# A change to a kernel

A Trainium2 kernel in Tile for eight cores. Each change is traced through the code before it is run; then its result is given, and at the end why.

## The inputs

From the reference program:

~~~python
kernel_name = 'mk_adj_resnorm_d4_adj_r2_5f2e8d'
~~~

The reference program's inputs, by name, type and shape, before any split over the cores:

~~~text
x: bfloat16 [4096, 128]
adj: bfloat16 [4096, 4096]
L0_gnn_v_node_feats: bfloat16 [4096, 128]
L0_gnn_uv_W1: bfloat16 [128, 128]
L0_gnn_uv_b1: bfloat16 [128]
L0_gnn_uv_W2: bfloat16 [128, 128]
L0_gnn_uv_b2: bfloat16 [128]
L0_gnn_uv_W3: bfloat16 [128, 128]
L0_gnn_uv_b3: bfloat16 [128]
L0_gnn_vu_W1: bfloat16 [128, 128]
L0_gnn_vu_b1: bfloat16 [128]
L0_gnn_vu_W2: bfloat16 [128, 128]
L0_gnn_vu_b2: bfloat16 [128]
L0_gnn_vu_W3: bfloat16 [128, 128]
L0_gnn_vu_b3: bfloat16 [128]
L1_gnn_t: bfloat16 [1]
L1_gnn_alpha: bfloat16 [1]
L1_gnn_W: bfloat16 [128, 128]
L1_gnn_b: bfloat16 [128]
L2_gnn_W: bfloat16 [128, 256]
L2_gnn_b: bfloat16 [128]
L3_gnn_W1: bfloat16 [128, 128]
L3_gnn_f1: bfloat16 [4096]
L3_gnn_W2: bfloat16 [128, 128]
L3_gnn_f2: bfloat16 [4096]
~~~

## The kernel

This version passes the check below.

~~~python
from concourse import bass, mybir
from concourse.masks import make_identity
ROWS = ("core_a", "core_b", "hbm")
def input_shard_spec():
    return {
        "adj": (ROWS, None),
        "L3_gnn_f1": (ROWS,),
        "L3_gnn_f2": (ROWS,),
    }
class Task:
    def __init__(self, eng, dur, deps, fn, prio):
        self.eng, self.dur, self.deps, self.fn, self.prio = eng, dur, deps, fn, prio
        self.start = None
class Plan:
    LAT = {
        ("pe", "act"): 0.20, ("pe", "dve"): 0.20, ("pe", "pe"): 0.0,
        ("act", "pe"): 0.15, ("dve", "pe"): 0.15,
        ("act", "dve"): 0.15, ("dve", "act"): 0.15, ("act", "act"): 0.0, ("dve", "dve"): 0.06,
        ("act", "pool"): 0.10, ("dve", "pool"): 0.10,
        ("pool", "pe"): 1.35, ("pool", "sp"): 1.35,
    }
    def __init__(self):
        self.tasks = []
    def add(self, eng, dur, deps, fn, prio=0.0, at=0.0):
        t = Task(eng, dur, [d for d in deps if d is not None], fn, prio)
        t.at = at
        self.tasks.append(t)
        return t
    def schedule(self):
        users = {}
        left = {}
        for t in self.tasks:
            left[t] = len(t.deps)
            for d in t.deps:
                users.setdefault(d, []).append(t)
        avail = {}
        free = {}
        def ready(t):
            r = t.at
            for d in t.deps:
                r = max(r, d.start + d.dur + self.LAT.get((d.eng, t.eng), 0.1))
            return r
        for t in self.tasks:
            if not left[t]:
                avail.setdefault(t.eng, []).append((ready(t), t))
        order = []
        while len(order) < len(self.tasks):
            best = None
            for e, lst in avail.items():
                if not lst:
                    continue
                f = free.get(e, 0.0)
                s = max(f, min(r for r, _ in lst))
                r, t = min(((r, t) for r, t in lst if r <= s), key=lambda a: (a[1].prio, a[0]))
                if best is None or s < best[0]:
                    best = (s, e, r, t)
            s, e, r, t = best
            avail[e].remove((r, t))
            t.start = s
            free[e] = s + t.dur
            order.append(t)
            for u in users.get(t, ()):
                left[u] -= 1
                if not left[u]:
                    avail.setdefault(u.eng, []).append((ready(u), u))
        return order
    def fill(self, order, eng, items, t_end):
        busy = sorted((t.start, t.start + t.dur) for t in order if t.eng == eng)
        cur, placed, items = 0.0, [], list(items)
        for b0, b1 in busy + [(t_end, t_end)]:
            while items:
                dur, nb, fn = items[0]
                s = max(cur, nb)
                if s + dur + 0.1 > b0:
                    break
                t = Task(eng, dur, [], fn, 0)
                t.start = s
                placed.append(t)
                cur = s + dur
                items.pop(0)
            cur = max(cur, b1)
        return placed, items
def kernel(tc, ins, outs):
    nc = tc.nc
    bf = mybir.dt.bfloat16
    f32 = mybir.dt.float32
    AF = mybir.ActivationFunctionType
    ALU = mybir.AluOpType
    X = mybir.AxisListType.X
    out = outs[0]
    NS = 10
    with (
        tc.sbuf_pool(name="const", bufs=1) as cp,
        tc.sbuf_pool(name="work", bufs=4) as wp,
        tc.psum_pool(name="acc", bufs=1) as ap,
        tc.psum_pool(name="small", bufs=4) as sp,
    ):
        anat = [cp.tile([128, 4, 512], bf, name=f"anat{j}") for j in range(8)]
        at = cp.tile([128, 32, 512], bf, name="at")
        xs = cp.tile([128, 8, 512], bf, name="xs")
        every = [[cp.tile([128, 8, 128], bf, name=f"ev{k}_{t}") for t in range(4)] for k in range(NS)]
        fin = [cp.tile([128, 8, 2, 128], bf, name=f"fin{t}") for t in range(2)]
        junk = cp.tile([128, 512], bf, name="junk")
        nc.vector.memset(junk[:], 0.0)
        jp = sp.tile([128, 512], f32, name="ps", tag="ps")
        for _ in range(8):
            nc.tensor.matmul(jp[:], junk[:, 0:128], junk[:], start=True, stop=True)
        ident = cp.tile([128, 128], bf, name="ident")
        make_identity(nc, ident[:])
        pid = nc.gpsimd.partition_id()
        adjv = ins["adj"][:, :].rearrange("(p t) c -> p t c", t=4)
        xv = ins["x"][:, :].rearrange("(j p t) f -> p j (t f)", p=128, t=4)
        for j in range(8):
            nc.sync.dma_start(out=anat[j][:], in_=adjv[:, :, j * 512 : j * 512 + 512])
            if j % 2 == 0:
                nc.sync.dma_start(out=xs[:, j : j + 2, :], in_=xv[:, j : j + 2, :])
        wt = {}
        def load_w(n, eng):
            w = ins[n]
            wt[n] = cp.tile([128, w.shape[1]], bf, name=n)
            eng.dma_start(out=wt[n][:], in_=w[:, :])
        bnames = ["L0_gnn_uv_b1", "L0_gnn_uv_b2", "L0_gnn_uv_b3", "L0_gnn_vu_b1", "L0_gnn_vu_b2", "L0_gnn_vu_b3"]
        braw = cp.tile([128, 8], bf, name="braw")
        bia = cp.tile([128, 8], f32, name="bia")
        nc.vector.memset(braw[:], 0.0)
        load_w("L0_gnn_uv_W1", nc.gpsimd)
        for i, n in enumerate(bnames):
            if i < 3:
                nc.gpsimd.dma_start(out=braw[:, i : i + 1], in_=ins[n][:].rearrange("(p o) -> p o", o=1))
        load_w("L0_gnn_uv_W2", nc.gpsimd)
        load_w("L0_gnn_uv_W3", nc.gpsimd)
        load_w("L0_gnn_vu_W1", nc.gpsimd)
        for i, n in enumerate(bnames):
            if i >= 3:
                nc.gpsimd.dma_start(out=braw[:, i : i + 1], in_=ins[n][:].rearrange("(p o) -> p o", o=1))
        bcol = {n: i for i, n in enumerate(bnames)}
        for n in ("L0_gnn_vu_W2", "L0_gnn_vu_W3", "L1_gnn_W", "L2_gnn_W", "L3_gnn_W1", "L3_gnn_W2"):
            load_w(n, nc.sync)
        ones = cp.tile([1, 128], bf, name="ones")
        nc.vector.memset(ones[:], 1.0)
        eps = cp.tile([128, 1], f32, name="eps")
        nc.vector.memset(eps[:], 1e-5)
        warm = cp.tile([128, 1], f32, name="warm")
        nc.scalar.activation(warm[:], eps[:], AF.Sqrt)
        brow3 = cp.tile([1, 128], bf, name="brow3")
        nc.sync.dma_start(out=brow3[:], in_=ins["L0_gnn_uv_b3"][:].rearrange("(o f) -> o f", o=1))
        brow_l2 = cp.tile([1, 128], bf, name="brow_l2")
        nc.sync.dma_start(out=brow_l2[:], in_=ins["L2_gnn_b"][:].rearrange("(o f) -> o f", o=1))
        b1raw = cp.tile([128, 128], bf, name="b1raw")
        nc.sync.dma_start(out=b1raw[:], in_=ins["L1_gnn_b"][:].partition_broadcast(128))
        fraw = cp.tile([128, 2, 4], bf, name="fraw")
        nc.sync.dma_start(out=fraw[:, 0, :], in_=ins["L3_gnn_f1"][:].rearrange("(p t) -> p t", t=4))
        nc.sync.dma_start(out=fraw[:, 1, :], in_=ins["L3_gnn_f2"][:].rearrange("(p t) -> p t", t=4))
        ff = cp.tile([128, 2, 4], f32, name="ff")
        alraw = cp.tile([128, 1], bf, name="alraw")
        nc.sync.dma_start(out=alraw[:], in_=ins["L1_gnn_alpha"][:].partition_broadcast(128))
        al = cp.tile([128, 2], f32, name="al")
        xoraw = cp.tile([128, 512], bf, name="xoraw")
        nc.gpsimd.dma_start(
            out=xoraw[:], in_=ins["x"][bass.ds(pid * 512, 512), :].rearrange("(p t) f -> p (t f)", t=4)
        )
        x1 = [cp.tile([128, 128], f32, name=f"x1_{t}") for t in range(4)]
        x2 = [cp.tile([128, 128], f32, name=f"x2_{t}") for t in range(4)]
        x3 = [cp.tile([128, 128], f32, name=f"x3_{t}") for t in range(4)]
        x1b = [cp.tile([128, 128], bf, name=f"x1b_{t}") for t in range(4)]
        x2b = [cp.tile([128, 128], bf, name=f"x2b_{t}") for t in range(4)]
        x3b = [cp.tile([128, 128], bf, name=f"x3b_{t}") for t in range(4)]
        x1T = [cp.tile([128, 128], f32, name=f"x1T_{t}") for t in range(4)]
        x2T = [cp.tile([128, 128], bf, name=f"x2T_{t}") for t in range(4)]
        inv = cp.tile([128, 4], f32, name="inv")
        rparts = cp.tile([128, 4, 8], f32, name="rparts")
        w1T = cp.tile([128, 128], bf, name="w1T")
        wsT = cp.tile([128, 128], bf, name="wsT")
        wnT = cp.tile([128, 128], bf, name="wnT")
        deg = cp.tile([128, 4], f32, name="deg")
        msk = cp.tile([128, 4], f32, name="msk")
        P = Plan()
        accs = {}
        boxes = {}
        def acc_of(step, o):
            if (step, o) not in accs:
                accs[step, o] = ap.tile([128, 128], f32, name=f"acc{o}", tag=f"acc{o}")
            return accs[step, o]
        def sm(key, dt=f32, shape=(128, 128)):
            if key not in boxes:
                boxes[key] = sp.tile(list(shape), dt, name="ps", tag="ps")
            return boxes[key]
        def wk(key, tag, dt):
            if key not in boxes:
                boxes[key] = wp.tile([128, 128], dt, name=tag, tag=tag)
            return boxes[key]
        ACT_B, ACT_N, DVE_P, DVE_S = 0.25, 0.16, 0.26, 0.20
        MM = 0.067
        CH = -1.0
        with tc.collective(
            replica_groups=[list(range(8))],
            shared_outs=[e[:] for k in range(NS) for e in every[k]] + [f[:] for f in fin],
            sems=4 * NS + 4,
        ) as cc:
            nuse = {}
            def send(k, t, mine, dep):
                def fn():
                    s = cc.sems[4 * k + t]
                    dst = every[k][t][:] if k < NS else fin[t // 2][:, :, t % 2, :]
                    inc = cc.remote_dma_broadcast_einops(dst, mine()[:], remote_sem=s, repeat="R p f -> S p R f")
                    cc.wait_inc(s, inc, acquire=[dst])
                return P.add("pool", 0.05, [dep], fn)
            def mm(key, pairs, deps, n=128):
                def fn():
                    ps = sm(key)
                    for i, (a, b) in enumerate(pairs):
                        nc.tensor.matmul(ps[:], a(), b(), start=(i == 0), stop=(i == len(pairs) - 1))
                return P.add("pe", MM * len(pairs), deps, fn, CH)
            def lrelu(key, src, bname, dep):
                c = bcol[bname]
                def f1():
                    nc.scalar.activation(
                        wk((key, "t"), "lt", bf)[:], src()[:], AF.Identity, bias=bia[:, c : c + 1]
                    )
                def f2():
                    t = boxes[key, "t"]
                    nc.vector.scalar_tensor_tensor(
                        wk((key, "h"), "lh", bf)[:], t[:], 0.01, t[:], op0=ALU.mult, op1=ALU.max
                    )
                a = P.add("act", ACT_B, [dep], f1, CH)
                b = P.add("dve", DVE_S, [a], f2, CH)
                return (lambda: boxes[key, "h"][:]), a, b
            def W(n, lo=0, hi=128):
                return lambda: wt[n][:, lo:hi]
            def mlp_mid(key, src, tag, dep):
                h, ev, d = lrelu((key, 1), src, f"L0_gnn_{tag}_b1", dep)
                m = mm((key, "z2"), [(W(f"L0_gnn_{tag}_W2"), h)], [d])
                h, _, d = lrelu((key, 2), lambda: boxes[key, "z2"], f"L0_gnn_{tag}_b2", m)
                return h, ev, d
            def mlp_send(key, src, tag, nxt, k, t, dep):
                h, ev, d = mlp_mid(key, src, tag, dep)
                m = mm((key, "z3"), [(W(f"L0_gnn_{tag}_W3"), h)], [d])
                h, _, d = lrelu((key, 3), lambda: boxes[key, "z3"], f"L0_gnn_{tag}_b3", m)
                m = mm((key, "p"), [(h, W(f"L0_gnn_{nxt}_W1"))], [d])
                c = P.add(
                    "act", ACT_N, [m],
                    lambda: nc.scalar.copy(wk((key, "m"), "mine", bf)[:], boxes[key, "p"][:]), CH,
                )
                return ev, send(k, t, lambda: boxes[key, "m"], c)
            def ln(key, y, dst_bf, dst_f32, dep):
                st = lambda: boxes[key, "st"]
                mv = lambda: boxes[key, "mv"]
                rs = lambda: boxes[key, "rs"]
                def f1():
                    boxes[key, "st"] = wp.tile([128, 6], f32, name="st", tag="st")
                    boxes[key, "mv"] = wp.tile([128, 2], f32, name="mv", tag="mv")
                    boxes[key, "rs"] = wp.tile([128, 1], f32, name="rs", tag="rs")
                    nc.vector.bn_stats(st()[:], y()[:])
                a = P.add("dve", 0.2, [dep], f1, CH)
                a = P.add("dve", 0.08, [a], lambda: nc.vector.bn_aggr(mv()[:], st()[:]), CH)
                a = P.add(
                    "act", 0.19, [a],
                    lambda: nc.scalar.activation(rs()[:], mv()[:, 1:2], AF.Sqrt, bias=eps[:, 0:1]), CH,
                )
                a = P.add("dve", 0.09, [a], lambda: nc.vector.reciprocal(rs()[:], rs()[:]), CH)
                def norm(dst):
                    nc.vector.tensor_scalar(
                        dst()[:], y()[:], mv()[:, 0:1], rs()[:, 0:1], op0=ALU.subtract, op1=ALU.mult
                    )
                a = P.add("dve", 0.26, [a], lambda: norm(dst_bf), CH)
                if dst_f32 is not None:
                    P.add("dve", 0.26, [a], lambda: norm(dst_f32), 0.5)
                return a
            def transpose_to(key, dst, src, dep, scale=None, prio=0.5):
                def f1():
                    nc.tensor.transpose(sm((key, "tr"), bf)[:], src(), ident[:])
                def f2():
                    ps = boxes[key, "tr"]
                    if scale is None:
                        nc.scalar.copy(dst, ps[:])
                    else:
                        nc.scalar.activation(dst, ps[:], AF.Copy, scale=scale)
                a = P.add("pe", MM, [dep], f1, prio)
                return P.add("act", ACT_B, [a], f2, prio)
            def post(step, t, dep):
                key = (step, t)
                src = lambda: accs[step, t]
                z = lambda: boxes[key, "z"][:]
                p2 = lambda: boxes[key, "p2"]
                def zcopy(fn=None):
                    return P.add(
                        "act", ACT_N, [dep],
                        fn or (lambda: nc.scalar.copy(wk((key, "z"), "z", bf)[:], src()[:])), CH,
                    )
                if step == 1:
                    e = zcopy()
                    m = mm((key, "p2"), [(W("L0_gnn_uv_W1"), z)], [e])
                    _, s = mlp_send(key, p2, "uv", "vu", 0, t, m)
                    return e, s
                if step in (2, 4):
                    return mlp_send(key, src, "vu", "uv", step - 1, t, dep)
                if step == 3:
                    return mlp_send(key, src, "uv", "vu", 2, t, dep)
                if step == 5:
                    h, e, d = mlp_mid(key, src, "uv", dep)
                    m = mm((key, "p2"), [(lambda: ones[:], lambda: brow3[:]), (h, W("L0_gnn_uv_W3"))], [d])
                    a = P.add(
                        "act", ACT_N, [m],
                        lambda: nc.scalar.activation(wk((key, "r"), "rr", f32)[:], p2()[:], AF.Relu, scale=0.99), CH,
                    )
                    a = P.add(
                        "dve", DVE_P, [a],
                        lambda: nc.vector.scalar_tensor_tensor(
                            wk((key, "q"), "qq", f32)[:], p2()[:], 0.01, boxes[key, "r"][:],
                            op0=ALU.mult, op1=ALU.add,
                        ), CH,
                    )
                    a = P.add(
                        "dve", DVE_S, [a],
                        lambda: nc.vector.tensor_add(
                            wk((key, "y"), "y", f32)[:], boxes[key, "q"][:], xoraw[:, t * 128 : t * 128 + 128]
                        ), CH,
                    )
                    a = ln(key, lambda: boxes[key, "y"], lambda: x1b[t], lambda: x1[t], a)
                    s = send(4, t, lambda: x1b[t], a)
                    transpose_to((key, "T"), x1T[t][:], lambda: x1b[t][:], a, scale=al[:, 1:2])
                    return e, s
                if step == 6:
                    e = P.add(
                        "dve", DVE_P, [dep],
                        lambda: nc.vector.scalar_tensor_tensor(
                            wk((key, "z"), "z", bf)[:], src()[:], al[:, 0:1], x1T[t][:], op0=ALU.mult, op1=ALU.add
                        ), CH,
                    )
                    m = mm((key, "p2"), [(z, lambda: w1T[:])], [e])
                    a = P.add(
                        "dve", DVE_P, [m],
                        lambda: nc.vector.scalar_tensor_tensor(
                            wk((key, "q"), "qq", f32)[:], p2()[:], inv[:, t : t + 1], b1raw[:],
                            op0=ALU.mult, op1=ALU.add,
                        ), CH,
                    )
                    a = P.add(
                        "dve", DVE_S, [a],
                        lambda: nc.vector.scalar_tensor_tensor(
                            wk((key, "y"), "y", f32)[:], boxes[key, "q"][:], 0.0, x1[t][:], op0=ALU.max, op1=ALU.add
                        ), CH,
                    )
                    a = ln(key, lambda: boxes[key, "y"], lambda: x2b[t], lambda: x2[t], a)
                    s = send(5, t, lambda: x2b[t], a)
                    transpose_to((key, "T"), x2T[t][:], lambda: x2b[t][:], a)
                    return e, s
                if step == 7:
                    e = zcopy()
                    m = mm(
                        (key, "p2"),
                        [
                            (lambda: ones[:], lambda: brow_l2[:]),
                            (lambda: x2T[t][:], lambda: wsT[:]),
                            (z, lambda: wnT[:]),
                        ],
                        [e],
                    )
                    a = P.add(
                        "dve", DVE_P, [m],
                        lambda: nc.vector.tensor_add(wk((key, "y"), "y", f32)[:], p2()[:], x2[t][:]), CH,
                    )
                    a = ln(key, lambda: boxes[key, "y"], lambda: x3b[t], lambda: x3[t], a)
                    return e, send(6, t, lambda: x3b[t], a)
                if step in (8, 9):
                    if step == 8:
                        e = zcopy()
                        wn = "L3_gnn_W1"
                        fin_fn = lambda: nc.scalar.activation(
                            wk((key, "m"), "mine", bf)[:], p2()[:], AF.Copy, scale=ff[:, 0, t : t + 1]
                        )
                    else:
                        e = zcopy(lambda: nc.scalar.activation(wk((key, "z"), "z", bf)[:], src()[:], AF.Relu))
                        wn = "L3_gnn_W2"
                        fin_fn = lambda: nc.scalar.copy(wk((key, "m"), "mine", bf)[:], p2()[:])
                    m = mm((key, "p2"), [(z, W(wn))], [e])
                    a = P.add("act", ACT_B, [m], fin_fn, CH)
                    return e, send(step - 1, t, lambda: boxes[key, "m"], a)
                if step == 10:
                    e = P.add(
                        "act", ACT_B, [dep],
                        lambda: nc.scalar.activation(
                            wk((key, "m"), "mine", bf)[:], src()[:], AF.Copy, scale=ff[:, 1, t : t + 1]
                        ), CH,
                    )
                    return e, send(9, t, lambda: boxes[key, "m"], e)
                e = P.add(
                    "dve", DVE_P, [dep],
                    lambda: nc.vector.tensor_add(wk((key, "y"), "y", f32)[:], src()[:], x3[t][:]), CH,
                )
                a = ln(key, lambda: boxes[key, "y"], lambda: wk((key, "m"), "mine", bf), None, e)
                return e, send(10, t, lambda: boxes[key, "m"], a)
            strip_at = [3.2, 5.6, 7.2, 9.6, 11.2, 13.6, 15.2, 17.5]
            evs = {}
            for j in range(8):
                for h in range(2):
                    def tr(j=j, h=h):
                        ps = sm(("T", j, h), bf, (128, 2, 512))
                        for q in range(2):
                            c0 = h * 2 + q
                            for t in range(4):
                                nc.tensor.transpose(
                                    ps[:, q, t * 128 : t * 128 + 128], anat[j][:, t, c0 : c0 + 509 : 4], ident[:]
                                )
                    def ev(j=j, h=h):
                        ps = boxes["T", j, h]
                        dst = at[:, 4 * j + 2 * h : 4 * j + 2 * h + 2, :]
                        if h == 0:
                            nc.vector.tensor_copy(dst, ps[:])
                        else:
                            nc.scalar.copy(dst, ps[:])
                    prev = evs.get((j - 2, h))
                    a = P.add("pe", 8 * MM, [prev], tr, 0.1, at=strip_at[j])
                    evs[j, h] = P.add("dve" if h == 0 else "act", 0.6 if h == 0 else 0.9, [a], ev, -2.0)
            cnt = {}
            last = {}
            def first_unit(step, o, j, h):
                n = cnt.get((step, o), 0)
                cnt[step, o] = n + 1
                acc = acc_of(step, o)
                for q in range(2):
                    tp = 2 * h + q
                    nc.tensor.matmul(
                        acc[:],
                        xs[:, j, tp * 128 : tp * 128 + 128],
                        at[:, 4 * j + tp, o * 128 : o * 128 + 128],
                        start=(n == 0 and q == 0),
                        stop=(n == 15 and q == 1),
                    )
            frees, sends = {}, {}
            for o in range(4):
                us = [
                    P.add("pe", 2 * MM, [evs[j, h]], (lambda o=o, j=j, h=h: first_unit(1, o, j, h)), 1 + o * 0.1)
                    for j in range(8)
                    for h in range(2)
                ]
                frees[1, o], sends[1, o] = post(1, o, None) if False else (None, None)
                last[1, o] = us
            def join(us):
                return P.add("none", 0.0, us, lambda: None, -9)
            for i, (dst, lo, n) in enumerate(
                ((w1T, 0, "L1_gnn_W"), (wsT, 0, "L2_gnn_W"), (wnT, 128, "L2_gnn_W"))
            ):
                transpose_to(("wT", i), dst[:], W(n, lo, lo + 128), None, prio=50)
                P.tasks[-2].at = 24.0
            G = 2
            def unit(step, o, s, g):
                acc = acc_of(step, o)
                for j in range(g * G, g * G + G):
                    n = cnt.get((step, o), 0)
                    cnt[step, o] = n + 1
                    a = at[:, 4 * j + s, o * 128 : o * 128 + 128]
                    u = every[step - 2][s][:, j, :]
                    lhs, rhs = (a, u) if step >= 10 else (u, a)
                    nc.tensor.matmul(
                        acc[:], lhs, rhs, start=(n == 0), stop=(n == 31)
                    )
            Plan.LAT["pe", "none"] = 0.0
            for e in ("act", "dve"):
                Plan.LAT["none", e] = 0.20
            Plan.LAT["none", "pe"] = 0.0
            for step in range(1, 12):
                if step > 1:
                    for o in range(4):
                        last[step, o] = [
                            P.add(
                                "pe", G * MM, [sends[step - 1, s], frees[step - 1, o]],
                                (lambda step=step, o=o, s=s, g=g: unit(step, o, s, g)),
                                step + o * 0.1 + s * 0.01 + g * 0.001,
                            )
                            for s in range(4)
                            for g in range(8 // G)
                        ]
                for o in range(4):
                    frees[step, o], sends[step, o] = post(step, o, join(last[step, o]))
            ov = out[:, :].rearrange("(r p t) f -> p r t f", p=128, t=4)
            for h in range(2):
                P.add(
                    "sp", 0.1, [sends[11, 2 * h], sends[11, 2 * h + 1]],
                    lambda h=h: nc.sync.dma_start(out=ov[:, :, 2 * h : 2 * h + 2, :], in_=fin[h][:]),
                )
            order = P.schedule()
            t_l1 = min(t.start for t in order if t is frees[6, 0])
            def rs_dve(t, c):
                nc.vector.tensor_reduce(
                    rparts[:, t, c : c + 1], anat[c][:, t, :], axis=X, op=ALU.add
                )
            chunks = [(0.62, strip_at[c] + 0.3, (lambda t=t, c=c: rs_dve(t, c))) for c in range(8) for t in range(4)]
            placed, rest = P.fill(order, "dve", chunks, t_l1 - 5.0)
            assert not rest
            def inv_deg():
                nc.vector.tensor_reduce(deg[:], rparts[:], axis=X, op=ALU.add)
                nc.vector.tensor_scalar(deg[:], deg[:], al[:, 0:1], al[:, 1:2], op0=ALU.mult, op1=ALU.add)
                nc.vector.tensor_scalar(msk[:], deg[:], 0.0, None, op0=ALU.is_equal)
                nc.vector.tensor_add(deg[:], deg[:], msk[:])
                nc.vector.reciprocal(deg[:], deg[:])
                nc.vector.tensor_scalar(msk[:], msk[:], -1.0, 1.0, op0=ALU.mult, op1=ALU.add)
                nc.vector.tensor_mul(inv[:], deg[:], msk[:])
            def consts1():
                nc.vector.tensor_copy(bia[:], braw[:])
            def consts2():
                nc.vector.tensor_copy(ff[:], fraw[:])
                nc.vector.tensor_copy(al[:, 0:1], alraw[:])
                nc.vector.tensor_scalar(al[:, 1:2], alraw[:], -1.0, 1.0, op0=ALU.mult, op1=ALU.add)
            more, rest = P.fill(
                order + placed, "dve",
                [(0.1, 18.0, consts1), (0.4, 24.0, consts2), (1.0, max(t.start for t in placed) + 0.7, inv_deg)],
                t_l1 - 1.0,
            )
            assert not rest
            seq = sorted(
                [(t.start, i, t) for i, t in enumerate(order)]
                + [(t.start, -1, t) for t in placed + more],
                key=lambda a: a[:2],
            )
            with tc.manual_schedule():
                for _, _, t in seq:
                    t.fn()
~~~

## The check

Each version is built for the chip and then run in the instruction-level simulator with its race detector on. The run must end, and the outputs must be finite and agree with the reference within bounds. A version can fail by a data race, a semaphore race, a deadlock, NaN or inf, wrong values, a read of memory that it has not written, or a refusal by the build. The simulator fills memory that was never written with NaN and refuses most reads of bytes that still belong to an earlier tile. Tile gives a tile its slot at its first write; tiles of one tag take their slots in the order in which the code first writes them, while other ready work may be reordered; a deadlock over slots is found when the kernel is built.

## Change 1, to the kernel above

~~~diff
--- before.py
+++ after.py
@@ -95,9 +95,9 @@
         tc.psum_pool(name="acc", bufs=1) as ap,
         tc.psum_pool(name="small", bufs=4) as sp,
     ):
-        anat = [cp.tile([128, 4, 512], bf, name=f"anat{j}") for j in range(8)]
+        anat = [[cp.tile([128, 1024], bf, name=f"anat{t}_{c}") for c in range(4)] for t in range(4)]
         at = cp.tile([128, 32, 512], bf, name="at")
-        xs = cp.tile([128, 8, 512], bf, name="xs")
+        xs = [cp.tile([128, 2, 512], bf, name=f"xs{c}") for c in range(4)]
         every = [[cp.tile([128, 8, 128], bf, name=f"ev{k}_{t}") for t in range(4)] for k in range(NS)]
         fin = [cp.tile([128, 8, 2, 128], bf, name=f"fin{t}") for t in range(2)]
         junk = cp.tile([128, 512], bf, name="junk")
@@ -110,10 +110,11 @@
         pid = nc.gpsimd.partition_id()
         adjv = ins["adj"][:, :].rearrange("(p t) c -> p t c", t=4)
         xv = ins["x"][:, :].rearrange("(j p t) f -> p j (t f)", p=128, t=4)
-        for j in range(8):
-            nc.sync.dma_start(out=anat[j][:], in_=adjv[:, :, j * 512 : j * 512 + 512])
-            if j % 2 == 0:
-                nc.sync.dma_start(out=xs[:, j : j + 2, :], in_=xv[:, j : j + 2, :])
+        for t in range(4):
+            for c in range(4):
+                nc.sync.dma_start(out=anat[t][c][:], in_=adjv[:, t, c * 1024 : c * 1024 + 1024])
+                if t == 0:
+                    nc.sync.dma_start(out=xs[c][:], in_=xv[:, 2 * c : 2 * c + 2, :])
         wt = {}
         def load_w(n, eng):
             w = ins[n]
@@ -390,49 +391,49 @@
                 )
                 a = ln(key, lambda: boxes[key, "y"], lambda: wk((key, "m"), "mine", bf), None, e)
                 return e, send(10, t, lambda: boxes[key, "m"], a)
-            strip_at = [3.2, 5.6, 7.2, 9.6, 11.2, 13.6, 15.2, 17.5]
+            adj_at = [3.1 + 1.6 * c for c in range(4)] + [9.0 + 0.8 * i for i in range(12)]
             evs = {}
-            for j in range(8):
-                for h in range(2):
-                    def tr(j=j, h=h):
-                        ps = sm(("T", j, h), bf, (128, 2, 512))
-                        for q in range(2):
-                            c0 = h * 2 + q
-                            for t in range(4):
-                                nc.tensor.transpose(
-                                    ps[:, q, t * 128 : t * 128 + 128], anat[j][:, t, c0 : c0 + 509 : 4], ident[:]
-                                )
-                    def ev(j=j, h=h):
-                        ps = boxes["T", j, h]
-                        dst = at[:, 4 * j + 2 * h : 4 * j + 2 * h + 2, :]
-                        if h == 0:
+            for t in range(4):
+                for c in range(4):
+                    i = 4 * t + c
+                    def tr(t=t, c=c):
+                        ps = sm(("T", t, c), bf, (128, 8, 128))
+                        for q in range(8):
+                            c0 = (q // 4) * 512 + q % 4
+                            nc.tensor.transpose(ps[:, q, :], anat[t][c][:, c0 : c0 + 509 : 4], ident[:])
+                    def ev(t=t, c=c):
+                        ps = boxes["T", t, c]
+                        dst = at[:, 8 * c : 8 * c + 8, t * 128 : t * 128 + 128]
+                        if c % 2 == 0:
                             nc.vector.tensor_copy(dst, ps[:])
                         else:
                             nc.scalar.copy(dst, ps[:])
-                    prev = evs.get((j - 2, h))
-                    a = P.add("pe", 8 * MM, [prev], tr, 0.1, at=strip_at[j])
-                    evs[j, h] = P.add("dve" if h == 0 else "act", 0.6 if h == 0 else 0.9, [a], ev, -2.0)
+                    prev = evs.get(divmod(i - 2, 4))
+                    a = P.add("pe", 8 * MM, [prev], tr, 0.1 + 0.3 * t, at=adj_at[i])
+                    evs[t, c] = P.add("dve" if c % 2 == 0 else "act", 0.6 if c % 2 == 0 else 0.9, [a], ev, -2.0)
             cnt = {}
             last = {}
-            def first_unit(step, o, j, h):
-                n = cnt.get((step, o), 0)
-                cnt[step, o] = n + 1
-                acc = acc_of(step, o)
-                for q in range(2):
-                    tp = 2 * h + q
+            def first_unit(o, c, h):
+                acc = acc_of(1, o)
+                for q in range(2 * h, 2 * h + 2):
+                    n = cnt.get((1, o), 0)
+                    cnt[1, o] = n + 1
                     nc.tensor.matmul(
                         acc[:],
-                        xs[:, j, tp * 128 : tp * 128 + 128],
-                        at[:, 4 * j + tp, o * 128 : o * 128 + 128],
-                        start=(n == 0 and q == 0),
-                        stop=(n == 15 and q == 1),
+                        xs[c][:, q // 4, (q % 4) * 128 : (q % 4) * 128 + 128],
+                        at[:, 8 * c + q, o * 128 : o * 128 + 128],
+                        start=(n == 0),
+                        stop=(n == 31),
                     )
             frees, sends = {}, {}
             for o in range(4):
                 us = [
-                    P.add("pe", 2 * MM, [evs[j, h]], (lambda o=o, j=j, h=h: first_unit(1, o, j, h)), 1 + o * 0.1)
-                    for j in range(8)
-                    for h in range(2)
+                    P.add(
+                        "pe", 2 * MM, [evs[o, c]], (lambda o=o, c=c, h=h: first_unit(o, c, h)), 0.2 + o * 0.3,
+                        at=4.6 + 1.6 * c,
+                    )
+                    for c in range(4)
+                    for h in range(4)
                 ]
                 frees[1, o], sends[1, o] = post(1, o, None) if False else (None, None)
                 last[1, o] = us
@@ -483,9 +484,9 @@
             t_l1 = min(t.start for t in order if t is frees[6, 0])
             def rs_dve(t, c):
                 nc.vector.tensor_reduce(
-                    rparts[:, t, c : c + 1], anat[c][:, t, :], axis=X, op=ALU.add
+                    rparts[:, t, c : c + 1], anat[t][c // 2][:, (c % 2) * 512 : (c % 2) * 512 + 512], axis=X, op=ALU.add
                 )
-            chunks = [(0.62, strip_at[c] + 0.3, (lambda t=t, c=c: rs_dve(t, c))) for c in range(8) for t in range(4)]
+            chunks = [(0.62, adj_at[4 * t + c // 2] + 0.3, (lambda t=t, c=c: rs_dve(t, c))) for t in range(4) for c in range(8)]
             placed, rest = P.fill(order, "dve", chunks, t_l1 - 5.0)
             assert not rest
             def inv_deg():
~~~

### Trace

1. Diff, hunk by hunk.
 - Tiles: `anat` goes from 8 tiles [128,4,512] to a 4×4 grid of [128,1024]; `xs` goes from one [128,8,512] tile to four of [128,2,512].
 - Loads: 16 adjacency DMAs by (t,c), with one `xs[c]` DMA after each of the t=0 ones, all on `nc.sync`.
 - Transposes: 16 tasks keyed (t,c), tag `ps`, shape (128,8,128) bf16; evacuation into `at[:, 8c:8c+8, t*128:...]`; new times `adj_at`, new priorities.
 - `first_unit(o, c, h)`: reads `xs[c]` and `at`, writes `acc{o}`; depends only on `evs[o, c]`, priority 0.2 + 0.3·o.
 - Row sums: `rs_dve` reads `anat[t][c // 2]`; the chunk list is reordered by t.

2. Space. `anat` was 8 × 4096 B = 32 KiB per partition and is now 16 × 2048 B = 32 KiB. `xs` was 8192 B and is now 4 × 2048 B. The transpose tile is 8·128·2 = 2048 B, one bank, as 2·512·2 was. Four `acc` banks plus four `ps` banks make eight. No growth.

3. Do the loads land the right columns? `adjv[:, t, c*1024 : c*1024+1024]` fills `anat[t][c]`, row 4p+t on partition p. `xv[:, 2c:2c+2, :]` has shape [128,2,512], the tile's shape. All tiles are written whole before use. Closed by these lines.

4. Transposed indexing. For c=0, q=0: c0=0, columns 0,4,...,508, so `at[:,0]` is node block j=0, s=0. For q=5: c0=512+1=513, slice 513:1022:4, the last column being 513+508=1021, inside 1024; destination 5 = 4·1+1, so j=1, s=1. For c=3, q=7: c0=515, last column 1023; destination 31. This agrees with `at[:, 4*j+s, ...]` in `unit`. The destination of `ev` is [128,8,128], the PSUM shape. The transpose output is bf16 for bf16 input, with 256-byte aligned even runs, which the Trainium skill's PSUM page gives as landing in place. Indexing closes.

5. `first_unit`: c=0, h=0 gives q=0,1, reading `xs[0][:, 0, 0:128]` and `[128:256]`. c=3, h=3 gives q=6,7, reading `xs[3][:, 1, 256:384]` and `[384:512]` with `at` indices 30, 31. These are j=7, tp=2,3. Per o there are 4·4·2 = 32 matmuls; `start` at n=0 and `stop` at n=31, counted in emission order. Each o has its own `acc` bank, so no other group's start clears its bits. Values are right here.

6. `prev = evs.get(divmod(i - 2, 4))`: i=0 gives (-1,2), absent; i=1 gives (-1,3), absent; i=2 gives (0,0); i=15 gives (3,1). So at most two transpose tiles are outstanding in `ps`. Could the step-1 chains now running beside them exhaust the four slots? One chain holds about one `ps` tile at a time, and a chain of roughly 4 µs against 3.2 µs between rows leaves about two chains alive, so about four in all. No cycle is visible, though this is a plan estimate.

7. Row sums. `rparts[:, t, c]` for c=0..7 reads `anat[t][c//2]` halves 0:512 and 512:1024; every column is covered once. The chunk list needs 32·0.62 = 19.84 µs of DVE gaps before `t_l1 - 5.0`; steps 2 to 5 alone hold about 8.6 µs of matmul each, so gaps remain and `assert not rest` should hold.

8. When does the step-1 chain now begin? Before, every `first_unit` set needed all eight strips, the last with `at` 17.5. Now `last[1, 0]` depends only on `evs[0, 0..3]`. `adj_at[3]` = 3.1+4.8 = 7.9; the transpose takes 8·0.067 = 0.536, latency 0.20, and ACT evacuation 0.9, so `evs[0,3]` ends near 9.5. `first_unit` for c=3 has `at` = 4.6+4.8 = 9.4, and its priority 0.2 beats t=1's transposes at 0.4. Its four units take about 0.54, so `join(last[1,0])` falls near 10.3.

9. What follows at that time? `post(1, 0, ...)`: zcopy on ACT at about 10.5, p2 matmul near 10.8, then `lrelu` f1: `nc.scalar.activation(..., AF.Identity, bias=bia[:, c : c + 1])` with planned start near 11.1. Chains o=1 and o=2 follow at roughly 3 µs intervals, still below 18.

10. Who writes `bia`? `bia = cp.tile([128, 8], f32, name="bia")` is followed by `nc.vector.memset(braw[:], 0.0)`, which is on `braw`, not on `bia`. The only writer is `consts1`: `nc.vector.tensor_copy(bia[:], braw[:])`. It enters `more` through `(0.1, 18.0, consts1)`, and `fill` uses `s = max(cur, nb)`, so its start is at least 18.0. The diff leaves that entry alone.

11. Does emission follow those starts? `seq` is sorted on `(t.start, ...)` and `t.fn()` runs in that order inside `tc.manual_schedule()`. So f1 of (1,0), near 11, is issued before `consts1`, at 18.0 or later. Could the dependency tracker repair it? It takes read-after-write from the order in which instructions are written; a read written before the first write gets no producer, and the later copy becomes a write after that read. In addition `bia` has no slot until its first write. In the older version the last strip at 17.5 put the first f1 past about 19.5, after 18.0, so the constant held there.

12. Other constants on the same list. `consts2` at 24.0 writes `ff` and `al`; apart from `inv_deg`, which reads `al`, their first readers are step 5's x1T scaling and steps 6, 8 and 10, tens of microseconds later, since steps 2 to 4 each carry about 8.6 µs of PE work. `inv_deg` follows `consts2` in the list and precedes step 6. These stay ordered.

13. Early step-2 units: `unit(2, 0, s, g)` needs `sends[1, s]` and `frees[1, 0]`, and reads `at` columns 0:128, complete after row 0. `every[0][t]` is separate per k and t and is acquired by `wait_inc`. No overwrite arises.

14. Weighing. Indexing, space and accumulation close. The unsatisfied place is `bia`: the plan issues at least the first-layer activation of row group 0 about 7 µs ahead of the only write of that tile, a fixed consequence of the plan on every schedule. The forecast is a read of never-written memory; NaN in the result would be only its consequence.

Verdict before the run: it reads memory that it has not written, or goes out of bounds (chance of passing: 4 in 100).

### Result

The version read memory that it had not written, or went out of bounds.

~~~text
concourse.bass_interp.WorkerFailure: Worker process crashed during simulation: 1 (exit code 1), 2 (exit code 1), 3 (exit code 1), 4 (exit code 1), 5 (exit code 1), 6 (exit code 1), 7 (exit code 1), 8 (exit code 1)
Worker 1 raised RuntimeError: Attempt to read data for sbuf tensor bia_208 (id: 72) accessed memory that's uninitialized
(The other workers' errors are in this exception's `raised`, and on stderr.)
~~~

## Trying a fix

Steps 10 and 11 found it: `bia_208` is `bia`, whose only writer `consts1` is planned at 18.0 or later, behind row group 0's first bias activation near 11. The repair must emit that copy first; its planned lower bound is the one stale number.

~~~diff
--- before.py
+++ after.py
@@ -506,5 +506,5 @@
             more, rest = P.fill(
                 order + placed, "dve",
-                [(0.1, 18.0, consts1), (0.4, 24.0, consts2), (1.0, max(t.start for t in placed) + 0.7, inv_deg)],
+                [(0.1, 3.0, consts1), (0.4, 24.0, consts2), (1.0, max(t.start for t in placed) + 0.7, inv_deg)],
                 t_l1 - 1.0,
             )
~~~

The first planned VectorE task is the evacuation at 3.836, so 3.0 + 0.1 + 0.1 fits and `consts1` precedes every bias activation. Its copy waits for the `braw` loads, which need nothing later from VectorE, so no cycle arises. No space is added. `al`, `ff` and `inv` keep their order. The remaining risk is a hidden fault downstream, such as the weight transposes, planned at low priority, being placed after their first readers. Chance of passing: 88 in 100.

The patched version passed the check.

The pass confirms that the copy's planned place was the fault; the patched version was not run on a chip. The patch cures it, since the write now comes before each bias read, but still by a fixed time. VectorE's first evacuation is now queued behind a copy that waits for all six bias loads. Adding the copy to the plan as a task before `P.schedule()`, with `lrelu`'s f1 depending on it, would also mend it.

## Why change 1 failed

The rule, that unwritten memory may as a rule not be read, comes from the check. Before the change the last strip started at 17.5, and its evacuations kept every bias read past about 19.7, so the time constant happened to hold. A chip would likely be harmed (not run): by the code, the bias would be whatever bytes lay there.

The trace in hindsight. Steps 8, 10 and 11 decided it. Two timings are loose. Step 9's "planned start near 11.1" overlooks the priority -2.0 evacuation `evs[1, 1]`, which holds ACT from about 10.99 to 11.89, so the read falls near 11.9, also where the try says "near 11", and the gap in step 14 is about 6 µs, not "about 7 µs". Step 9 also puts the chains "at roughly 3 µs intervals" and o=2 "still below 18"; the same tally gives first bias reads near 16.5 for o=1 and near 21 for o=2, since each ACT-side transpose waits through `prev` for the evacuation two before it, and `evs[3, 1]` then holds ACT from about 20.2 to 21.1. Neither touches the finding. Step 6's slot count was an estimate: reaching simulation settles the build and with it the row-sum assertion, and the patched version keeps those lines. Its pass also settles the early step-2 units in the simulator.

To carry over. When a change lets a hand-planned chain start earlier, check every constant placed by a fixed time instead of a dependency, and compare its write time with the first read's new start.
